# A change to a kernel

A Trainium2 kernel in Tile. Each change is traced through the code before it is run; then its result is given, and at the end why.

## The inputs

From the reference program:

~~~python
kernel_name = 'mk_adj_preln_d2_adj_512_86c548'
def setup_inputs(seed: int = 0):
    np.random.seed(seed)
    _w = jnp.asarray
    def _rec_inputs():
        import jax
        import jax.numpy as jnp
        _gk = jax.random.key(seed)
        x = -0.0003929 + 0.9999 * jax.random.normal(jax.random.fold_in(_gk, 1), (32, 512, 512), jnp.float32)
        _w = (1.0 + jnp.arange(512, dtype=jnp.float32)) ** -0.5
        _w = _w / _w.mean()
        _pij = jnp.clip(0.0078125 * _w[:, None] * _w[None, :], 0.0, 1.0)
        _a = jax.random.uniform(jax.random.fold_in(_gk, 2), (512, 512)) < _pij
        _a = jnp.logical_or(_a, jnp.eye(512, dtype=bool))
        _af = _a.astype(jnp.float32)
        _af = _af * jax.random.uniform(jax.random.fold_in(_gk, 3), (512, 512), jnp.float32, 0.05, 1)
        adj = _af
        return x, adj
    x, adj = _rec_inputs()
    def _L0_gnn_setup():
        import jax, jax.numpy as jnp
        import numpy as np
        B, N, D, O = (8, 4096, 512, 512)
        key = jax.random.key(seed)
        k1, k2, k3, k4 = jax.random.split(key, 4)
        x = jax.random.normal(k1, (B, N, D), dtype=jnp.float32)
        adj = jax.random.uniform(k2, (N, N), dtype=jnp.float32)
        weight = jax.random.normal(k3, (D, O), dtype=jnp.float32) * 0.02
        bias = jax.random.normal(k4, (O,), dtype=jnp.float32) * 0.02
        return {'x': x, 'adj': adj, 'weight': weight, 'bias': bias}
    _L0_gnn_all = _L0_gnn_setup()
    _L0_gnn_in = {k: v for k, v in _L0_gnn_all.items() if k in ('weight', 'bias', )}
    del _L0_gnn_all
    def _L1_gnn_setup():
        import jax, jax.numpy as jnp
        import numpy as np
        B, N, D, H = (4, 2048, 512, 8)
        HD = D // H
        key = jax.random.key(seed)
        ks = jax.random.split(key, 10)
        x = jax.random.normal(ks[0], (B, N, D), dtype=jnp.float32)
        adj = (jax.random.uniform(ks[1], (N, N)) < 0.1).astype(jnp.float32)
        s = 1.0 / np.sqrt(D)
        Wq = jax.random.normal(ks[2], (D, D), dtype=jnp.float32) * s
        Wk = jax.random.normal(ks[3], (D, D), dtype=jnp.float32) * s
        Wv = jax.random.normal(ks[4], (D, D), dtype=jnp.float32) * s
        Wo = jax.random.normal(ks[5], (D, D), dtype=jnp.float32) * s
        bq = jnp.zeros((D,), jnp.float32)
        bk = jnp.zeros((D,), jnp.float32)
        bv = jnp.zeros((D,), jnp.float32)
        bo = jnp.zeros((D,), jnp.float32)
        return {'x': x, 'adj': adj, 'Wq': Wq, 'bq': bq, 'Wk': Wk, 'bk': bk, 'Wv': Wv, 'bv': bv, 'Wo': Wo, 'bo': bo}
    _L1_gnn_all = _L1_gnn_setup()
    _L1_gnn_in = {k: v for k, v in _L1_gnn_all.items() if k in ('Wq', 'bq', 'Wk', 'bk', 'Wv', 'bv', 'Wo', 'bo', )}
    del _L1_gnn_all
    return {
        "x": x,
        "adj": adj,
        "L0_gnn_weight": _L0_gnn_in["weight"],
        "L0_gnn_bias": _L0_gnn_in["bias"],
        "L1_gnn_Wq": _L1_gnn_in["Wq"],
        "L1_gnn_bq": _L1_gnn_in["bq"],
        "L1_gnn_Wk": _L1_gnn_in["Wk"],
        "L1_gnn_bk": _L1_gnn_in["bk"],
        "L1_gnn_Wv": _L1_gnn_in["Wv"],
        "L1_gnn_bv": _L1_gnn_in["bv"],
        "L1_gnn_Wo": _L1_gnn_in["Wo"],
        "L1_gnn_bo": _L1_gnn_in["bo"],
    }
~~~

## The kernel

This version passes the check below.

~~~python
from contextlib import ExitStack
import concourse.bass as bass
import concourse.tile as tile
from concourse import mybir
from concourse.masks import make_identity
from concourse._compat import with_exitstack
F32 = mybir.dt.float32
I32 = mybir.dt.int32
U32 = mybir.dt.uint32
AF = mybir.ActivationFunctionType
ALU = mybir.AluOpType
AX = mybir.AxisListType
PSUM = bass.MemoryType.PSUM
DRAM = bass.MemoryType.DRAM
P = 128
HD = 64
EPS = 1e-5
NEG = 1e9
ROOM = 336, 384
@with_exitstack
def gnn_two_layers(ctx: ExitStack, tc: tile.TileContext, x, adj, w0, b0, wq, bq, wk, bk, wv, bv, wo, bo, out):
    nc = tc.nc
    B, N, D = x.shape
    C = N // P
    DC = D // P
    keep = ctx.enter_context(tc.tile_pool(name="keep", bufs=1))
    def big(name):
        return keep.tile([P, C, N], F32, name=name)
    xs, hs = [big(f"x{i}") for i in range(5)], [big(f"h0_{i}") for i in range(2)]
    adjT, yT, w0_s, sel, wvo = big("adjT"), big("yT"), big("w0_s"), big("sel"), big("wvo")
    adjT_s, w0_t, wvo_t = (keep.tile([P, 4, 2, N // 2], F32, name=n) for n in ("adjT_s", "w0_t", "wvo_t"))
    wv_s, wo_s = xs[3], xs[4]
    cvo = keep.tile([P, D], F32, name="cvo")
    cvo_c = keep.tile([P, DC], F32, name="cvo_c")
    b0_r = keep.tile([P, D], F32, name="b0_r")
    used = keep.tile([P, C], F32, name="used")
    before = keep.tile([P, C + 1], F32, name="before")
    idx = keep.tile([P, C, 8], U32, name="idx")
    flag = keep.tile([1, 1], I32, name="flag")
    ident = keep.tile([P, P], F32, name="ident")
    ones = keep.tile([P, P], F32, name="ones")
    mhalf = keep.tile([P, C], F32, name="mhalf")
    kept = dict(xs=xs, hs=hs, adjT=adjT, yT=yT, w0_s=w0_s, sel=sel, wv_s=wv_s, wo_s=wo_s, wvo=wvo, adjT_s=adjT_s, w0_t=w0_t,
                wvo_t=wvo_t, cvo=cvo, cvo_c=cvo_c, b0_r=b0_r, used=used, before=before, idx=idx, ident=ident, ones=ones, mhalf=mhalf)
    with ExitStack() as tmp, tc.manual_schedule():
        look = tmp.enter_context(tc.tile_pool(name="look", bufs=1))
        small = tmp.enter_context(tc.tile_pool(name="small0", bufs=4))
        ps_l = tmp.enter_context(tc.tile_pool(name="ps_l", bufs=1, space=PSUM))
        adj_s, mask = (look.tile([P, C, N], F32, name=n) for n in ("adj_s", "mask"))
        part = look.tile([P, D], F32, name="part")
        wt = [look.tile([P, DC, D], F32, name=f"wt{i}") for i in range(2)]
        bt = [look.tile([P, DC], F32, name=f"bt{i}") for i in range(2)]
        bv_c = look.tile([P, DC], F32, name="bv_c")
        wvT = yT
        def rows(w, c, n):
            return w.rearrange("(c p) o -> p c o", p=P)[:, c:c + n, :]
        for i, (t, w, c) in enumerate([(wv_s, wv, 0)] + [(wo_s, wo, c) for c in range(DC)] +
                                      [(wv_s, wv, c) for c in range(1, DC)]):
            (nc.sync, nc.scalar)[i % 2].dma_start(t[:, c:c + 1, :], rows(w, c, 1))
        for t, w in ((adj_s, adj), (xs[0], x[0])):
            for c in (0, 2):
                nc.sync.dma_start(t[:, c:c + 2, :], rows(w, c, 2))
        for t, w in [(wt[0], wq), (wt[1], wk), (w0_s, w0)] + [(xs[1], x[1])] * (B > 1):
            nc.sync.dma_start(t, rows(w, 0, C))
        make_identity(nc, ident)
        nc.gpsimd.memset(ones, 1.0)
        nc.gpsimd.memset(mhalf, -0.5)
        for t, v in ((bv_c, bv), (bt[0], bq), (bt[1], bk)):
            nc.gpsimd.dma_start(t, v.rearrange("(c p) -> p c", p=P))
        first = look.tile([P, 1], F32, name="first")
        nc.scalar.activation(first, ones[:, 0:1], AF.Relu)
        def transposed(t, dst):
            pts = [ps_l.tile([P, C, P], F32, name=f"pt{m}") for m in range(C)]
            for c in range(C):
                for m in range(C):
                    nc.tensor.transpose(pts[m][:, c, :], t[:, c, m * P:(m + 1) * P], ident)
                if c % 2 == 1:
                    yield
            for m in range(C):
                nc.scalar.copy(dst[:, m, :], pts[m].rearrange("p c q -> p (c q)"))
            yield
        def turn(i):
            pt = ps_l.tile([P, C, P], F32, name=f"pt{i}")
            for j in range(DC):
                nc.tensor.transpose(pt[:, j, :], wv_s[:, i, j * P:(j + 1) * P], ident)
            (nc.scalar.copy, nc.scalar.copy, nc.vector.tensor_copy, nc.vector.tensor_copy)[i](
                wvT[:, :, i * P:(i + 1) * P], pt)
        def scale(c):
            nc.scalar.activation(mask[:, c, :], adj_s[:, c, :], AF.Copy, bias=-1.0)
            nc.scalar.activation(mask[:, c, :], mask[:, c, :], AF.Copy, scale=NEG)
        norms = [Norm(nc, small, mhalf, xs[0], hs[0], [0, 1]), Norm(nc, small, mhalf, xs[0], hs[0], [2, 3])]
        top = look.tile([P, C, 8], F32, name="top")
        def peaks(c):
            nc.vector.max(top[:, c, :], mask[:, c, :])
            nc.vector.tensor_scalar(sel[:, c, :], mask[:, c, :], top[:, c, 0:1], None, op0=ALU.is_equal)
        def bias_part(j):
            if j == 0:
                nc.vector.tensor_scalar_mul(part, wo_s[:, 0, :], bv_c[:, 0:1])
            else:
                nc.vector.scalar_tensor_tensor(part, wo_s[:, j, :], bv_c[:, j:j + 1], part, op0=ALU.mult, op1=ALU.add)
        flips = transposed(adj_s, adjT)
        idle = ps_l.tile([P, C, P], F32, name="pt3")
        for i in range(14):
            nc.tensor.transpose(idle[:, i % C, :], ident, ident)
        turn(0)
        later = {(0, 2): 1, (1, 0): 2, (1, 2): 3}
        for i in range(DC):
            ps = ps_l.tile([P, D], F32, name="mm", bufs=2)
            for j in range(DC):
                if (i, j) in later:
                    turn(later[i, j])
                nc.tensor.matmul(ps, wvT[:, j, i * P:(i + 1) * P], wo_s[:, j, :], start=(j == 0), stop=(j == DC - 1))
            if i == 0:
                for j in range(DC):
                    bias_part(j)
            if i == 1:
                next(flips)
                peaks(0)
                peaks(1)
            if i == 2:
                next(flips)
                for n in (0, 1):
                    norms[0].stats(n)
                norms[0].power()
                for v, r in ((b0, b0_r), (bo, cvo)):
                    nc.gpsimd.dma_start(r, bass.AP(tensor=v.tensor, offset=v.offset, ap=[[0, P], [1, D]]))
                norms[1].stats(0)
                norms[0].offset()
                norms[1].stats(1)
                norms[1].power()
            nc.scalar.copy(wvo[:, i, :].rearrange("p (c q e) -> p q c e", q=4, c=4),
                           ps.rearrange("p (q c e) -> p q c e", q=4, c=4))
            if i < 2:
                scale(2 * i)
                scale(2 * i + 1)
            if i == 2:
                next(flips)
                norms[0].relu(0)
                norms[0].relu(1)
                peaks(2)
                norms[1].offset()
                peaks(3)
                norms[1].relu(0)
                norms[1].relu(1)
        both = look.tile([P, N], F32, name="both")
        nc.vector.tensor_add(both, sel[:, 0, :], sel[:, 1, :])
        for c in range(2, C):
            nc.vector.tensor_add(both, both, sel[:, c, :])
        gap = look.tile([P, C], F32, name="gap")
        nc.vector.tensor_sub(gap, top[:, :, 0], top[:, :, 1])
        least = look.tile([P, 1], F32, name="least")
        nc.vector.tensor_reduce(least, gap, AX.X, ALU.min)
        for i in range(4):
            sum_b(nc, adjT_s, adjT, i)
        sums = look.tile([P, 4], F32, name="sums")
        few = ps_l.tile([P, 4, C], F32, name="few")
        many = ps_l.tile([P, 4, C], F32, name="many")
        count, need, sure = (look.tile([P, 1], F32, name=n) for n in ("count", "need", "sure"))
        def squares(i):
            nc.scalar.activation(bt[i], bt[i], AF.Square, accum_out=sums[:, 2 * i + 1:2 * i + 2])
            nc.scalar.activation(wt[i], wt[i], AF.Square, accum_out=sums[:, 2 * i:2 * i + 1])
        def decide():
            nc.vector.tensor_reduce(count, many[:, 0, :], AX.X, ALU.add)
            fits = look.tile([P, 1], F32, name="fits")
            nc.vector.tensor_scalar(fits, count, float(ROOM[0]), None, op0=ALU.is_le)
            nc.vector.tensor_scalar(count, count, float(ROOM[1]), fits, op0=ALU.is_le, op1=ALU.add)
            nc.vector.tensor_reduce(need, many[:, 1, :], AX.X, ALU.add)
            nc.vector.tensor_scalar(need, need, 130.0, 1000.0, op0=ALU.mult, op1=ALU.add)
            nc.vector.tensor_tensor(sure, least, need, ALU.is_gt)
            nc.vector.tensor_mul(sure, sure, count)
        for d in range(DC):
            ps = ps_l.tile([P, N], F32, name="mm", bufs=2)
            for m in range(C):
                if d == 2 and m == 1:
                    nc.tensor.matmul(many[:, 0, :], ones, used, start=True, stop=True)
                    nc.tensor.matmul(many[:, 1, :], ones, sums, start=True, stop=True)
                if d == 3 and m == 2:
                    nc.tensor.matmul(few[0:1, 1, 0:1], sure, ones[:, 0:1], start=True, stop=True)
                if d == 3 and m == 0:
                    bias = ps_l.tile([P, D], F32, name="pt0")
                    nc.tensor.matmul(bias, ones, part, start=True, stop=True)
                nc.tensor.matmul(ps, hs[0][:, m, d * P:(d + 1) * P], adjT[:, m, :], start=(m == 0), stop=(m == C - 1))
            if d == 0:
                squares(0)
            nc.scalar.copy(yT[:, d, 0:N // 2 if d == 3 else N], ps[:, 0:N // 2 if d == 3 else N])
            if d == 0:
                squares(1)
                for m in range(C):
                    nc.tensor.matmul(few[:, 0, m:m + 1], both[:, m * P:(m + 1) * P], ones[:, 0:1],
                                     start=True, stop=True)
                if B > 1:
                    norms.append(Norm(nc, small, mhalf, xs[1], hs[1], range(C)))
                    norms[2].stats(0)
                nc.vector.tensor_scalar_min(used, few[:, 0, :], 1.0)
                if B > 1:
                    for c in range(1, C):
                        norms[2].stats(c)
                    norms[2].power()
                for i in range(2):
                    sum_b(nc, w0_t, w0_s, i)
                if B > 1:
                    norms[2].offset()
            if d == 2:
                decide()
                nc.vector.memset(before[:, 0:1], 0.0)
                for m in range(1, C + 1):
                    nc.vector.tensor_add(before[:, m:m + 1], before[:, m - 1:m], many[:, 0, m - 1:m])
                for c in (0, 1):
                    nc.vector.max_index(idx[:, c, :], top[:, c, :], mask[:, c, :])
                for i in range(3):
                    sum_a(nc, wvo_t, wvo, i)
        nc.vector.tensor_copy(flag, few[0:1, 1, 0:1])
        for c in (2, 3):
            nc.vector.max_index(idx[:, c, :], top[:, c, :], mask[:, c, :])
        nc.vector.tensor_copy(yT[:, 3, N // 2:N], ps[:, N // 2:N])
        nc.vector.tensor_add(cvo, bias, cvo)
        nc.vector.tensor_mul(part.rearrange("p (c q e) -> p c q e", q=4, c=4),
                             cvo.rearrange("p (q c e) -> p c q e", q=4, c=4),
                             ident.rearrange("p (q e) -> p q e", q=4).unsqueeze(1).broadcast_to([P, 4, 4, 32]))
        nc.vector.tensor_reduce(cvo_c, part.rearrange("p (c n) -> p c n", c=DC), AX.X, ALU.add)
        if B > 1:
            for c in range(C):
                norms[2].relu(c)
        for c in range(C):
            nc.vector.tensor_add(xs[0][:, c, :], xs[0][:, c, :], b0_r)
    single = nc.values_load(flag[0:1, 0:1])
    with tc.If(single > 2 * P - 1) as cmp:
        single_path(tc, x, wv, bv, wo, bo, out, kept, ROOM[0])
    with cmp.Else():
        with tc.If(single > P - 1) as cmp2:
            single_path(tc, x, wv, bv, wo, bo, out, kept, ROOM[1])
        with cmp2.Else():
            general_path(tc, x, adj, wq, bq, wk, bk, wv, bv, wo, bo, out, kept)
def blk(t, chunks, cols, half=256):
    return t[:, 2 * chunks:2 * chunks + 2, cols * half:(cols + 1) * half]
def sum_a(nc, s, t, i):
    a11, a12, a21, a22 = blk(t, 0, 0), blk(t, 1, 0), blk(t, 0, 1), blk(t, 1, 1)
    if i == 0:
        nc.vector.tensor_add(s[:, 0], a21, a22)
    elif i == 1:
        nc.vector.tensor_sub(s[:, 1], s[:, 0], a11)
    elif i == 2:
        nc.vector.tensor_sub(s[:, 2], a11, a21)
    else:
        nc.vector.tensor_sub(s[:, 3], a12, s[:, 1])
def sum_b(nc, s, t, i, half=256):
    b11, b12, b21, b22 = blk(t, 0, 0, half), blk(t, 0, 1, half), blk(t, 1, 0, half), blk(t, 1, 1, half)
    if i == 0:
        nc.vector.tensor_sub(s[:, 0], b12, b11)
    elif i == 1:
        nc.vector.tensor_sub(s[:, 1], b22, s[:, 0])
    elif i == 2:
        nc.vector.tensor_sub(s[:, 2], b22, b12)
    else:
        nc.vector.tensor_sub(s[:, 3], b21, s[:, 1])
class Norm:
    def __init__(self, nc, small, mhalf, src, dst, chunks):
        self.nc, self.small, self.mhalf = nc, small, mhalf
        self.src, self.dst, self.chunks = src, dst, chunks
        n = len(chunks)
        self.mv = small.tile([P, n, nc.vector.BN_AGGR_DIM], F32, name="mv")
        self.rstd = small.tile([P, n], F32, name="rstd")
        self.off = small.tile([P, n], F32, name="off")
    def stats(self, i):
        st = self.small.tile([P, self.nc.vector.BN_STATS_DIM], F32, name="st")
        self.nc.vector.bn_stats(st, self.src[:, self.chunks[i], :])
        self.nc.vector.bn_aggr(self.mv[:, i, :], st)
    def power(self):
        n = len(self.chunks)
        ve = self.small.tile([P, n], F32, name="ve")
        self.nc.vector.tensor_scalar_add(ve, self.mv[:, :, 1], EPS)
        self.nc.gpsimd.tensor_tensor(self.rstd, ve, self.mhalf[:, 0:n], ALU.pow)
    def offset(self):
        self.nc.vector.scalar_tensor_tensor(self.off, self.mv[:, :, 0], -1.0, self.rstd, op0=ALU.mult, op1=ALU.mult)
    def relu(self, i, blocks=False):
        c = self.chunks[i]
        dst, src = self.dst[:, c, :], self.src[:, c, :]
        if blocks:
            dst = dst.rearrange("p (q c e) -> p c q e", q=4, c=4)
            src = src.rearrange("p (c q e) -> p c q e", q=4, c=4)
        self.nc.scalar.activation(dst, src, AF.Relu,
                                  bias=self.off[:, i:i + 1], scale=self.rstd[:, i:i + 1])
@with_exitstack
def single_path(ctx: ExitStack, tc: tile.TileContext, x, wv, bv, wo, bo, out, kept, room):
    nc = tc.nc
    B, N, D = x.shape
    C, DC = N // P, D // P
    HALF, WIDE = N // 2, room // 2
    S = (room + 31) // 32
    (xs, hs, adjT, yT, w0_s, sel, wvo, adjT_s, w0_t, wvo_t, cvo, cvo_c, b0_r, used, before, idx, ident, ones,
     mhalf) = (kept[k] for k in ("xs", "hs", "adjT", "yT", "w0_s", "sel", "wvo", "adjT_s", "w0_t", "wvo_t", "cvo",
                                 "cvo_c", "b0_r", "used", "before", "idx", "ident", "ones", "mhalf"))
    consts = ctx.enter_context(tc.tile_pool(name="consts", bufs=1))
    work = ctx.enter_context(tc.tile_pool(name="work", bufs=1))
    small = ctx.enter_context(tc.tile_pool(name="small", bufs=4))
    ps_m = ctx.enter_context(tc.tile_pool(name="ps_m", bufs=6, space=PSUM))
    ps_t = ctx.enter_context(tc.tile_pool(name="ps_t", bufs=2, space=PSUM))
    dram = ctx.enter_context(tc.tile_pool(name="dram", bufs=3, space=DRAM))
    X, H0 = {0: xs[0], 1: xs[1]}, {0: hs[0], 1: hs[1]}
    PUT, H0S, H1, HS, HC, HT, HTS, Z, ZT, ZR = {}, {}, {}, {}, {}, {}, {}, {}, {}, {}
    def load_x(b):
        X[b] = xs[b % 5]
        for c in range(C):
            nc.sync.dma_start(X[b][:, c, :], x[b, c * P:(c + 1) * P, :])
    def product(a, sa, bt, sb, take, half=HALF):
        def gemm(bank, lhs, rhs, first):
            for m in range(2):
                for k in range(2):
                    nc.tensor.matmul(bank[:, m, 0:half], lhs[:, k, m * P:(m + 1) * P], rhs[:, k, :],
                                     start=(first and m == 0 and k == 0), stop=(k == 1), skip_group_check=True)
        u, v, w = None, None, None
        for piece in ("p1", "p5", "u2", "c11", "c22", "c12", "c21"):
            if piece == "p1":
                u = bank = ps_m.tile([P, 2, HALF], F32, name="mm")
                gemm(u, blk(a, 0, 0), blk(bt, 0, 0, half), True)
            elif piece == "p5":
                v = bank = ps_m.tile([P, 2, HALF], F32, name="mm")
                gemm(v, sa[:, 0], sb[:, 0], True)
            elif piece == "u2":
                bank = u
                gemm(u, sa[:, 1], sb[:, 1], False)
            elif piece == "c11":
                w = bank = ps_m.tile([P, 2, HALF], F32, name="mm")
                gemm(w, blk(a, 1, 0), blk(bt, 1, 0, half), True)
            elif piece == "c22":
                bank = u
                gemm(u, sa[:, 2], sb[:, 2], False)
            elif piece == "c12":
                bank = v
                gemm(v, sa[:, 3], blk(bt, 1, 1, half), False)
            else:
                bank = u
                gemm(u, blk(a, 1, 1), sb[:, 3], False)
            meanwhile = yield
            for f in meanwhile or ():
                f()
            take(piece, bank[:, :, 0:half])
    PLACE = {"p1": (0, 0), "p5": (1, 1), "u2": (0, 1), "c11": (0, 0), "c22": (1, 1), "c12": (0, 1), "c21": (1, 0)}
    def take_new(t):
        def take(piece, bank):
            dst = blk(t, *PLACE[piece])
            if piece in ("c11", "c22", "c12"):
                nc.vector.tensor_add(dst, bank, dst)
            else:
                nc.scalar.copy(dst, bank)
        return take
    def take_z(t):
        def take(piece, bank):
            i, k = PLACE[piece]
            dst = blk(t, i, k, WIDE)
            if piece in ("c11", "c22", "c12"):
                nc.vector.tensor_add(dst, bank, dst)
            else:
                for m in range(2):
                    nc.scalar.activation(dst[:, m, :], bank[:, m, :], AF.Identity,
                                         bias=cvo_c[:, 2 * i + m:2 * i + m + 1])
        return take
    def take_onto(t):
        def take(piece, bank):
            dst = blk(t, *PLACE[piece])
            nc.vector.tensor_add(dst, bank, dst)
        return take
    dest = consts.tile([P, C], I32, name="dest")
    place = consts.tile([P, C], I32, name="place")
    pos = consts.tile([P, C], F32, name="pos")
    yTs = sel.rearrange("p c (a n) -> p c a n", a=2)
    num = ctx.enter_context(tc.tile_pool(name="num", bufs=1))
    upper = num.tile([P, P], F32, name="upper")
    other = num.tile([P, C], F32, name="other")
    gap = num.tile([P, 1], F32, name="gap")
    def number_rows():
        counts = ps_t.tile([P, DC, P], F32, name="pt")
        nc.tensor.matmul(counts[:, 1, 0:C], upper, used, start=True, stop=True)
        nc.tensor.matmul(counts[:, 2, 0:1], upper, ones[:, 0:1], start=True, stop=True)
        nc.vector.tensor_add(pos, counts[:, 1, 0:C], before[:, 0:C])
        for m in range(C):
            nc.vector.tensor_scalar(other[:, m:m + 1], counts[:, 2, 0:1], float(m * P), before[:, C:C + 1],
                                    op0=ALU.add, op1=ALU.add)
        nc.vector.tensor_sub(other, other, pos)
        nc.vector.tensor_sub(pos, pos, other)
        nc.vector.tensor_mul(pos, pos, used)
        nc.vector.tensor_add(pos, pos, other)
        nc.vector.tensor_copy(dest, pos)
    def places():
        table = dram.tile([N, 1], I32, name="table", bufs=1)
        nc.sync.dma_start(table.rearrange("(c p) o -> p (c o)", p=P), dest)
        return table
    def look_up(table):
        for c in range(C):
            nc.gpsimd.indirect_dma_start(
                out=place[:, c:c + 1], out_offset=None, in_=table,
                in_offset=bass.IndirectOffsetOnAxis(ap=idx[:, c, 0:1], axis=0))
    def norm(src, dst, chunks):
        return Norm(nc, small, mhalf, src, dst, chunks)
    def ln0(b):
        H0[b] = hs[b % 2]
        return norm(X[b], H0[b], range(C))
    def add_b0(b, c):
        nc.vector.tensor_add(X[b][:, c, :], X[b][:, c, :], b0_r)
    def h0_sum(b, i):
        if i == 0:
            H0S[b] = work.tile([P, 4, 2, HALF], F32, name="h0s")
        sum_a(nc, H0S[b], H0[b], i)
    def yT_sum(b, i):
        sum_a(nc, yTs, yT, i)
    def aggregate(b):
        return product(H0[b], H0S[b], adjT, adjT_s, take_new(yT))
    def layer0(b):
        return product(yT, yTs, w0_s, w0_t, take_onto(X[b]))
    def layer0_rows(b):
        for c in range(C):
            bank = ps_m.tile([P, D], F32, name="mm")
            for d in range(DC):
                nc.tensor.matmul(bank, yT[:, d, c * P:(c + 1) * P], w0_s[:, d, :], start=(d == 0), stop=(d == DC - 1))
            for f in (yield) or ():
                f()
            nc.vector.tensor_add(X[b][:, c, :], bank, X[b][:, c, :])
    def put_h(b, c):
        if c == 0:
            HS[b] = dram.tile([N, D], F32, name="hs")
        if b == B - 1:
            nc.sync.dma_start(HS[b].rearrange("(c p) d -> p c d", p=P)[:, c:c + 2, :], H1[b][:, c:c + 2, :])
            return
        for i in range(c, c + 2):
            stored = nc.gpsimd.indirect_dma_start(
                out=HS[b], out_offset=bass.IndirectOffsetOnAxis(ap=dest[:, i:i + 1], axis=0),
                in_=H1[b][:, i, :], in_offset=None)
            nc.gpsimd.memset(gap, 0.0)
            for other_rows in PUT.setdefault(b, []):
                tc.declare_no_dep(stored.ins, other_rows.ins, reason="other rows")
            PUT[b].append(stored)
    def get_h(b):
        HC[b] = work.tile([P, S, P], F32, name="hc")
        rows = HS[b].rearrange("(s j) (q f) -> q j s f", j=32, q=4)
        for q in range(4):
            load = nc.sync.dma_start(HC[b][32 * q:32 * q + 32, :, :], rows[q][:, 0:S, :])
            for stored in PUT[b]:
                tc.add_manual_dep(load.ins, stored.ins.name, mybir.DependencyInfo(
                    mybir.DependencyClass.Sync, mybir.DependencyReason.DATA), reason="all rows")
    def get_all(b):
        for c in range(C):
            nc.gpsimd.indirect_dma_start(
                out=hs[0][:, c, :], out_offset=None, in_=HS[b],
                in_offset=bass.IndirectOffsetOnAxis(ap=idx[:, c, 0:1], axis=0))
    def transpose_all(r):
        pt = ps_t.tile([P, DC, P], F32, name="pt")
        for d in range(DC):
            nc.tensor.transpose(pt[:, d, :], hs[0][:, r, d * P:(d + 1) * P], ident)
        nc.scalar.copy(hs[1][:, :, r * P:(r + 1) * P], pt)
    def add_cvo(b, c):
        nc.vector.tensor_add(X[b][:, c, :], X[b][:, c, :], cvo)
    def layer1_rows(b):
        for r in range(C):
            bank = ps_m.tile([P, D], F32, name="mm")
            for d in range(DC):
                if d == 2 and r + 1 < C:
                    transpose_all(r + 1)
                nc.tensor.matmul(bank, hs[1][:, d, r * P:(r + 1) * P], wvo[:, d, :], start=(d == 0), stop=(d == DC - 1))
            x_r = X[b][:, r, :].rearrange("p (q c e) -> p q c e", q=4, c=4)
            nc.vector.tensor_add(x_r, bank.rearrange("p (c q e) -> p q c e", q=4, c=4), x_r)
            nc.sync.dma_start(out[b, r * P:(r + 1) * P, :], X[b][:, r, :])
            for i in range(2):
                add_z(B - 3 + r // 2, 2 * (r % 2) + i, nc.sync if r < 2 else nc.scalar)
    def transpose_h(b, r):
        if r == 0:
            HT[b] = adjT[:, :, 0:32 * S] if b == B - 2 else work.tile([P, DC, 32 * S], F32, name="hT")
        s0, s1 = 4 * r, min(4 * r + 4, S)
        nc.vector.transpose(HT[b][:, :, 32 * s0:32 * s1].rearrange("p c (s j) -> p s c j", j=32),
                            HC[b][:, s0:s1, :].rearrange("p s (c e) -> p s c e", c=4))
    def hT_sum(b, i):
        if i == 0:
            HTS[b] = adjT_s[:, :, :, 0:WIDE] if b == B - 2 else work.tile([P, 4, 2, WIDE], F32, name="hTs")
        sum_b(nc, HTS[b], HT[b], i, WIDE)
    def layer1(b):
        ZT[b] = work.tile([P, DC, 32 * S], F32, name="h0s" if b == B - 2 else "zs")
        if room < 32 * S:
            nc.gpsimd.memset(ZT[b][:, :, room:32 * S], 0.0)
        return product(wvo, wvo_t, HT[b], HTS[b], take_z(ZT[b]), WIDE)
    def put_z(b, s0, s1):
        if b not in Z:
            Z[b] = dram.tile([32 * S, D], F32, name="z")
            ZR[b] = work.tile([P, S, P], F32, name="hc" if b == B - 2 else "zr")
        nc.vector.transpose(ZR[b][:, s0:s1, :].rearrange("p s (c e) -> p s c e", c=4),
                            ZT[b][:, :, 32 * s0:32 * s1].rearrange("p c (s j) -> p s c j", j=32))
        rows = Z[b].rearrange("(s j) (q f) -> q j s f", j=32, q=4)
        for q in range(4):
            eng = nc.scalar if q > 1 and (b, s0) == (B - 2, 0) else nc.sync
            eng.dma_start(rows[q][:, s0:s1, :], ZR[b][32 * q:32 * q + 32, s0:s1, :])
    def finish(b):
        for c in range(C):
            nc.gpsimd.indirect_dma_start(
                out=X[b][:, c, :], out_offset=None, in_=Z[b],
                in_offset=bass.IndirectOffsetOnAxis(ap=place[:, c:c + 1], axis=0), compute_op=ALU.add)
    late_z = {B - 3: sel, B - 2: yT}
    def fetch(b):
        for c in range(C):
            nc.gpsimd.indirect_dma_start(
                out=late_z[b][:, c, :], out_offset=None, in_=Z[b],
                in_offset=bass.IndirectOffsetOnAxis(ap=place[:, c:c + 1], axis=0))
    def add_z(b, c, eng):
        nc.vector.tensor_add(X[b][:, c, :], late_z[b][:, c, :], X[b][:, c, :])
        eng.dma_start(out[b, c * P:(c + 1) * P, :], X[b][:, c, :])
    def store(b):
        for c in range(C):
            nc.sync.dma_start(out[b, c * P:(c + 1) * P, :], X[b][:, c, :])
    def run(steps, work_by_step):
        if steps is None:
            for todo in work_by_step:
                for f in todo:
                    f()
            return
        next(steps)
        for todo in work_by_step:
            try:
                steps.send(todo)
            except StopIteration:
                return
    with tc.manual_schedule():
        nc.gpsimd.affine_select(out=upper, in_=ones, compare_op=ALU.is_ge, fill=0.0, base=-1,
                                pattern=[[1, P]], channel_multiplier=-1)
        for b in range(B + 1):
            todo = [[] for _ in range(21)]
            def put(batch, step, f, *args):
                if 0 <= batch < B:
                    todo[step].append(lambda: f(batch, *args))
            put(b - 2, 15 if b == B - 1 else 1, fetch if b > B - 2 else finish)
            if b < 2:
                put(b + 2, 2 * b, load_x)
            if b > 0:
                put(b + 3, 15, load_x)
            for i, step in enumerate((0, 1, 2, 3) if b != 1 else (1, 2, 3, 4)):
                put(b + 1, step, h0_sum, i)
            put(b - 2, 14 if b == B - 1 else 0, put_z, 0, 6)
            if b == B - 1:
                put(b - 2, 13, put_z, 6, S)
            for r, step in enumerate((10, 11, 12) if b in (1, B - 1) else (5, 7, 8) if b < B else ()):
                put(b - 1, step, transpose_h, r)
            for c, step in enumerate((1, 3, 9, 12) if b == 0 else (9, 10, 11, 12) if b == B - 2 else (14, 15, 17, 19)):
                put(b + 1, step, add_b0, c)
            if b < B:
                H1[b] = work.tile([P, C, D], F32, name="h1")
                halves = [norm(X[b], H1[b], [0, 1]), norm(X[b], H1[b], [2, 3])]
            put(b, 6 if b > 0 else 2, lambda b: halves[0].stats(0))
            put(b, 6 if b > 0 else 2, lambda b: halves[0].stats(1))
            put(b, 6 if b > 0 else 2, lambda b: halves[0].power())
            put(b, 7 if b > 0 else 3, lambda b: halves[1].stats(0))
            put(b, 7 if b > 0 else 3, lambda b: halves[0].offset())
            put(b, 10 if b == B - 1 else 8 if b > 0 else 7, lambda b: halves[0].relu(0, b < B - 1))
            put(b, 8 if b > 0 else 7, lambda b: halves[1].stats(1))
            put(b, 8 if b > 0 else 7, lambda b: halves[1].power())
            put(b, 10 if b == B - 1 else 9 if b > 0 else 7, lambda b: halves[0].relu(1, b < B - 1))
            put(b, 10 if b == B - 1 else 9, put_h, 0)
            put(b, 9 if b > 0 else 8, lambda b: halves[1].offset())
            put(b, 10 if b > 0 else 9, lambda b: halves[1].relu(0, b < B - 1))
            put(b, 10, lambda b: halves[1].relu(1, b < B - 1))
            put(b, 11, put_h, 2)
            if b < B - 1:
                put(b - 2, 12, store)
            if b < B - 1:
                put(b, 16, get_h)
            else:
                put(b, 13, get_all)
                for c in range(C):
                    put(b, 15 + c, add_cvo, c)
            for i, step in enumerate((12, 13, 13, 14) if b in (1, B - 1) else (11, 11, 12, 12) if b < B else ()):
                put(b - 1, step, hT_sum, i)
            for i, step in enumerate((13, 13, 13, 14) if b in (0, B - 2) else (14, 15, 16, 18)):
                put(b + 1, step, yT_sum, i)
            if b < B and b != B - 2:
                put(b - 1, 20, put_z, 6, S)
            ahead = []
            put(b + 2, 8, lambda b: ahead.append(ln0(b)))
            for c, step in enumerate((9, 10, 13, 13) if b > 0 else (8, 9, 10, 11)):
                put(b + 2, step, lambda b, c: ahead[0].stats(c), c)
            put(b + 2, 14 if b > 0 else 11, lambda b: ahead[0].power())
            put(b + 2, 17 if b > 0 else 12, lambda b: ahead[0].offset())
            for c, step in enumerate((17, 18, 19, 20) if b > 0 else (12, 13, 14, 14)):
                put(b + 2, step, lambda b, c: ahead[0].relu(c), c)
            if b == 0:
                put(0, 1, lambda b: number_rows())
                for i in (2, 3):
                    put(0, 12, lambda b, i: sum_b(nc, w0_t, w0_s, i), i)
                todo[3] += todo[4] + todo[5] + todo[6]
                run(layer0_rows(0), todo[0:4])
            if b == B - 1:
                put(b, 18, lambda b: transpose_all(0))
            if b == 1:
                tables = []
                put(1, 0, lambda b: tables.append(places()))
                put(1, 16, lambda b: look_up(tables[0]))
                put(1, 5, lambda b: sum_a(nc, wvo_t, wvo, 3))
            if 0 < b < B:
                run(layer0(b), todo[0:7])
            elif b == B:
                run(None, todo[0:7])
            run(aggregate(b + 1) if b + 1 < B else layer1(b - 2) if b < B else None, todo[7:14])
            run(layer1(b - 1) if 0 < b < B and b != B - 2 else None, todo[14:21])
        layer1_rows(B - 1)
@with_exitstack
def general_path(ctx: ExitStack, tc: tile.TileContext, x, adj, wq, bq, wk, bk, wv, bv, wo, bo, out, kept):
    nc = tc.nc
    B, N, D = x.shape
    H = D // HD
    C = N // P
    DC = D // P
    assert N == 512 and D == 512 and DC == H // 2
    xs, hs, adjT, yT, w0_s, mask, wv_s, wo_s, h1s, b0_r, ident = (
        kept[k] for k in ("xs", "hs", "adjT", "yT", "w0_s", "sel", "wv_s", "wo_s", "wvo", "b0_r", "ident"))
    consts = ctx.enter_context(tc.tile_pool(name="consts", bufs=1))
    work = ctx.enter_context(tc.tile_pool(name="work", bufs=2))
    small = ctx.enter_context(tc.tile_pool(name="small", bufs=5))
    ps_s = ctx.enter_context(tc.tile_pool(name="ps_s", bufs=4, space=PSUM))
    ps_t = ctx.enter_context(tc.tile_pool(name="ps_t", bufs=2, space=PSUM))
    ps_m = ctx.enter_context(tc.tile_pool(name="ps_m", bufs=2, space=PSUM))
    X = {}
    def load_x(b):
        X[b] = xs[b % 3]
        for c in range(C):
            nc.sync.dma_start(X[b][:, c, :], x[b, c * P:(c + 1) * P, :])
    def load_w(w, name):
        t = kept[name].rearrange("p a b n -> p a (b n)")
        nc.sync.dma_start(t, w.rearrange("(c p) o -> p c o", p=P))
        return t
    def load_row(v, t):
        nc.gpsimd.dma_start(t, bass.AP(tensor=v.tensor, offset=v.offset, ap=[[0, P], [1, D]]))
        return t
    def load_col(v, name):
        t = consts.tile([P, DC], F32, name=name)
        nc.gpsimd.dma_start(t, v.rearrange("(c p) -> p c", p=P))
        return t
    load_x(0)
    nc.scalar.dma_start(mask, adj.rearrange("(c p) m -> p c m", p=P))
    wq_s, bq_c = load_w(wq, "adjT_s"), load_col(bq, "bq_c")
    wk_s, bk_c = load_w(wk, "w0_t"), load_col(bk, "bk_c")
    bv_r, bo_r = load_row(bv, kept["cvo"]), load_row(bo, consts.tile([P, D], F32, name="bo_r"))
    mhalf = consts.tile([P, 1], F32, name="mhalf")
    nc.gpsimd.memset(mhalf, -0.5)
    for c in range(C):
        nc.vector.tensor_scalar(mask[:, c, :], mask[:, c, :], 1.0, NEG, op0=ALU.subtract, op1=ALU.mult)
    def norm_relu(src, dst):
        st = small.tile([P, nc.vector.BN_STATS_DIM], F32, name="st")
        nc.vector.bn_stats(st, src)
        mv = small.tile([P, nc.vector.BN_AGGR_DIM], F32, name="mv")
        nc.vector.bn_aggr(mv, st)
        ve = small.tile([P, 1], F32, name="ve")
        nc.vector.tensor_scalar_add(ve, mv[:, 1:2], EPS)
        rstd = small.tile([P, 1], F32, name="rstd")
        nc.gpsimd.tensor_tensor(rstd, ve, mhalf, ALU.pow)
        nc.vector.tensor_scalar(dst, src, mv[:, 0:1], 0.0, op0=ALU.subtract, op1=ALU.max)
        nc.scalar.activation(dst, dst, AF.Copy, scale=rstd)
    H0, YT, H1, H1T, Q, K, V, OT = {}, {}, {}, {}, {}, {}, {}, {}
    def ln0(b, c):
        if c == 0:
            H0[b] = hs[0]
        norm_relu(X[b][:, c, :], H0[b][:, c, :])
        nc.gpsimd.tensor_add(X[b][:, c, :], X[b][:, c, :], b0_r)
    def aggregate(b, d):
        if d == 0:
            YT[b] = hs[1]
        ps = ps_m.tile([P, N], F32, name="mm")
        for m in range(C):
            nc.tensor.matmul(ps, H0[b][:, m, d * P:(d + 1) * P], adjT[:, m, :], start=(m == 0), stop=(m == C - 1))
        nc.scalar.copy(YT[b][:, d, :], ps)
    def layer0(b, c):
        ps = ps_m.tile([P, D], F32, name="mm")
        for d in range(DC):
            nc.tensor.matmul(ps, YT[b][:, d, c * P:(c + 1) * P], w0_s[:, d, :], start=(d == 0), stop=(d == DC - 1))
        nc.vector.tensor_add(X[b][:, c, :], ps, X[b][:, c, :])
        H1[b, c] = h1s[:, c, :]
        norm_relu(X[b][:, c, :], H1[b, c])
        nc.gpsimd.tensor_add(X[b][:, c, :], X[b][:, c, :], bo_r)
    def transpose_h(b, c):
        if c == 0:
            H1T[b] = hs[1]
        pt = ps_t.tile([P, DC, P], F32, name="pt")
        for d in range(DC):
            nc.tensor.transpose(pt[:, d, :], H1[b, c][:, d * P:(d + 1) * P], ident)
        nc.vector.tensor_copy(H1T[b][:, :, c * P:(c + 1) * P], pt)
    def query(b, o):
        if o == 0:
            Q[b] = work.tile([P, DC, N], F32, name="q")
        ps = ps_m.tile([P, N], F32, name="mm")
        for d in range(DC):
            nc.tensor.matmul(ps, wq_s[:, d, o * P:(o + 1) * P], H1T[b][:, d, :], start=(d == 0), stop=(d == DC - 1))
        nc.vector.tensor_scalar(Q[b][:, o, :], ps, bq_c[:, o:o + 1], HD ** -0.5, op0=ALU.add, op1=ALU.mult)
    def key(b, o):
        if o == 0:
            K[b] = work.tile([P, DC, N], F32, name="k")
        ps = ps_m.tile([P, N], F32, name="mm")
        for d in range(DC):
            nc.tensor.matmul(ps, wk_s[:, d, o * P:(o + 1) * P], H1T[b][:, d, :], start=(d == 0), stop=(d == DC - 1))
        nc.scalar.activation(K[b][:, o, :], ps, AF.Identity, bias=bk_c[:, o:o + 1])
    def value(b, c):
        if c == 0:
            V[b] = work.tile([P, C, D], F32, name="v")
        ps = ps_m.tile([P, D], F32, name="mm")
        for d in range(DC):
            nc.tensor.matmul(ps, H1T[b][:, d, c * P:(c + 1) * P], wv_s[:, d, :], start=(d == 0), stop=(d == DC - 1))
        nc.vector.tensor_add(V[b][:, c, :], ps, bv_r)
    E, PT = {}, {}
    STEPS = C * H // 4
    TILES = [(0, 0), (0, 1), (1, 0), (1, 1)]
    def where(g):
        b, r = divmod(g, STEPS)
        p, r = divmod(r, C // 2)
        return b, p, 2 * r
    def scores(g):
        b, p, c0 = where(g)
        tiles = []
        for dc, s in TILES:
            c, rows = c0 + dc, slice(s * HD, (s + 1) * HD)
            ps = ps_s.tile([P, N], F32, name="s")
            nc.tensor.matmul(ps, Q[b][rows, p, c * P:(c + 1) * P], K[b][rows, p, :], start=True, stop=True)
            tiles.append(ps)
        for (dc, s), ps in zip(TILES, tiles):
            e = work.tile([P, N], F32, name="e", bufs=7)
            nc.vector.tensor_add(e, ps, mask[:, c0 + dc, :])
            nmax = small.tile([P, 1], F32, name="nmax")
            nc.vector.tensor_reduce(nmax, e, AX.X, ALU.max, negate=True)
            rs = small.tile([P, 1], F32, name="rs")
            nc.scalar.activation(e, e, AF.Exp, bias=nmax, accum_out=rs)
            ri = small.tile([P, 1], F32, name="ri")
            nc.vector.reciprocal(ri, rs)
            nc.vector.tensor_scalar_mul(e, e, ri)
            E[g, dc, s] = e
    def transpose_p(g, dc, s):
        b, p, c0 = where(g)
        c = c0 + dc
        if c == 0:
            PT[b, p, s] = work.tile([P, C, N], F32, name="pT", bufs=2)
        e = E.pop((g, dc, s))
        pt = ps_t.tile([P, C, P], F32, name="pt")
        for k in range(C):
            nc.tensor.transpose(pt[:, k, :], e[:, k * P:(k + 1) * P], ident)
        nc.scalar.copy(PT[b, p, s][:, :, c * P:(c + 1) * P], pt)
    def attend(b, p):
        if p == 0:
            OT[b] = yT
        ps = ps_m.tile([P, N], F32, name="mm")
        for k in range(C):
            for s in range(2):
                h = 2 * p + s
                nc.tensor.matmul(ps[s * HD:(s + 1) * HD, :], V[b][:, k, h * HD:(h + 1) * HD], PT[b, p, s][:, k, :],
                                 start=(k == 0), stop=(k == C - 1))
        nc.scalar.copy(OT[b][:, p, :], ps)
    def project(b, c):
        ps = ps_m.tile([P, D], F32, name="mm")
        for d in range(DC):
            nc.tensor.matmul(ps, OT[b][:, d, c * P:(c + 1) * P], wo_s[:, d, :], start=(d == 0), stop=(d == DC - 1))
        nc.vector.tensor_add(X[b][:, c, :], ps, X[b][:, c, :])
        nc.sync.dma_start(out[b, c * P:(c + 1) * P, :], X[b][:, c, :])
    plan = {}
    def at(first, piece, ahead, n=4):
        for i in range(n):
            plan.setdefault(divmod(first + i, 4), []).append((piece, ahead, i))
    at(0, aggregate, 1)
    at(4, project, -1)
    at(8, lambda b, i: load_x(b), 2, n=1)
    at(8, layer0, 1)
    at(14, transpose_h, 1)
    at(18, query, 1)
    at(22, key, 1)
    at(26, value, 1)
    at(20, ln0, 2)
    for c in range(C):
        ln0(0, c)
    if B > 1:
        load_x(1)
    for piece in (aggregate, layer0, transpose_h, query, key, value):
        for i in range(4):
            piece(0, i)
    if B > 1:
        for c in range(C):
            ln0(1, c)
    for g in range(B * STEPS + STEPS):
        b, r = divmod(g, STEPS)
        if b < B:
            scores(g)
        for slot, tile_ in enumerate(TILES):
            done = g - 1
            if 0 <= done < B * STEPS:
                transpose_p(done, *tile_)
            for piece, ahead, i in plan.get((r, slot), ()):
                if (b < B and 0 <= b + ahead < B) or (b == B and ahead == -1):
                    piece(b + ahead, i)
        done = g - 1
        if 0 <= done < B * STEPS and done % (C // 2) == C // 2 - 1:
            attend(*where(done)[:2])
_INS = ["x", "adj", "L0_gnn_weight", "L0_gnn_bias", "L1_gnn_Wq", "L1_gnn_bq", "L1_gnn_Wk", "L1_gnn_bk",
        "L1_gnn_Wv", "L1_gnn_bv", "L1_gnn_Wo", "L1_gnn_bo"]
_OUTS = [((32, 512, 512), "float32")]
def kernel(**inputs):
    import numpy as _np
    import concourse.bacc as _bacc
    import concourse.tile as _tile
    from concourse import mybir as _mybir
    from concourse.bass_utils import run_bass_kernel_spmd as _run
    nc = _bacc.Bacc("TRN2", target_bir_lowering=False, num_devices=1)
    arrays, args = {}, []
    for name in _INS:
        a = _np.ascontiguousarray(inputs[name])
        arrays[f"in_{name}_dram"] = a
        args.append(nc.dram_tensor(f"in_{name}_dram", a.shape, _mybir.dt.from_np(a.dtype), kind="ExternalInput").ap())
    for i, (shape, dtype) in enumerate(_OUTS):
        dt = _mybir.dt.from_np(_np.dtype(dtype))
        args.append(nc.dram_tensor(f"out_{i}_dram", shape, dt, kind="ExternalOutput").ap())
    with _tile.TileContext(nc) as tc:
        gnn_two_layers(tc, *args)
    r = _run(nc, [arrays], core_ids=[0])
    got = tuple(r.results[0][f"out_{i}_dram"] for i in range(len(_OUTS)))
    return got[0]
~~~

## The check

Each version is built for the chip and then run in the instruction-level simulator with its race detector on. The run must end, and the outputs must be finite and agree with the reference within bounds. A version can fail by a data race, a semaphore race, a deadlock, NaN or inf, wrong values, a read of memory that it has not written, or a refusal by the build. The simulator fills memory that was never written with NaN and refuses most reads of bytes that still belong to an earlier tile. Tile gives a tile its slot at its first write; tiles of one tag take their slots in the order in which the code first writes them, while other ready work may be reordered; a deadlock over slots is found when the kernel is built.

## Change 1, to the kernel above

~~~diff
--- before.py
+++ after.py
@@ -65,8 +65,6 @@
         make_identity(nc, ident)
         nc.gpsimd.memset(ones, 1.0)
         nc.gpsimd.memset(mhalf, -0.5)
-        for t, v in ((bv_c, bv), (bt[0], bq), (bt[1], bk)):
-            nc.gpsimd.dma_start(t, v.rearrange("(c p) -> p c", p=P))
         first = look.tile([P, 1], F32, name="first")
         nc.scalar.activation(first, ones[:, 0:1], AF.Relu)
         def transposed(t, dst):
@@ -100,9 +98,11 @@
                 nc.vector.scalar_tensor_tensor(part, wo_s[:, j, :], bv_c[:, j:j + 1], part, op0=ALU.mult, op1=ALU.add)
         flips = transposed(adj_s, adjT)
         idle = ps_l.tile([P, C, P], F32, name="pt3")
-        for i in range(14):
+        for i in range(20):
             nc.tensor.transpose(idle[:, i % C, :], ident, ident)
         turn(0)
+        for i in range(4):
+            nc.tensor.transpose(idle[:, i % C, :], ident, ident)
         later = {(0, 2): 1, (1, 0): 2, (1, 2): 3}
         for i in range(DC):
             ps = ps_l.tile([P, D], F32, name="mm", bufs=2)
@@ -110,9 +110,6 @@
                 if (i, j) in later:
                     turn(later[i, j])
                 nc.tensor.matmul(ps, wvT[:, j, i * P:(i + 1) * P], wo_s[:, j, :], start=(j == 0), stop=(j == DC - 1))
-            if i == 0:
-                for j in range(DC):
-                    bias_part(j)
             if i == 1:
                 next(flips)
                 peaks(0)
@@ -124,6 +121,8 @@
                 norms[0].power()
                 for v, r in ((b0, b0_r), (bo, cvo)):
                     nc.gpsimd.dma_start(r, bass.AP(tensor=v.tensor, offset=v.offset, ap=[[0, P], [1, D]]))
+                for d, r in ((bv_c, bv), (bt[0], bq), (bt[1], bk)):
+                    nc.gpsimd.dma_start(d, r.rearrange("(c p) -> p c", p=P))
                 norms[1].stats(0)
                 norms[0].offset()
                 norms[1].stats(1)
@@ -152,6 +151,8 @@
         nc.vector.tensor_reduce(least, gap, AX.X, ALU.min)
         for i in range(4):
             sum_b(nc, adjT_s, adjT, i)
+        for j in range(DC):
+            bias_part(j)
         sums = look.tile([P, 4], F32, name="sums")
         few = ps_l.tile([P, 4, C], F32, name="few")
         many = ps_l.tile([P, 4, C], F32, name="many")
@@ -182,7 +183,7 @@
                 nc.tensor.matmul(ps, hs[0][:, m, d * P:(d + 1) * P], adjT[:, m, :], start=(m == 0), stop=(m == C - 1))
             if d == 0:
                 squares(0)
-            nc.scalar.copy(yT[:, d, 0:N // 2 if d == 3 else N], ps[:, 0:N // 2 if d == 3 else N])
+            nc.scalar.copy(yT[:, d, :], ps)
             if d == 0:
                 squares(1)
                 for m in range(C):
@@ -210,10 +211,9 @@
                 for i in range(3):
                     sum_a(nc, wvo_t, wvo, i)
         nc.vector.tensor_copy(flag, few[0:1, 1, 0:1])
+        nc.vector.tensor_add(cvo, bias, cvo)
         for c in (2, 3):
             nc.vector.max_index(idx[:, c, :], top[:, c, :], mask[:, c, :])
-        nc.vector.tensor_copy(yT[:, 3, N // 2:N], ps[:, N // 2:N])
-        nc.vector.tensor_add(cvo, bias, cvo)
         nc.vector.tensor_mul(part.rearrange("p (c q e) -> p c q e", q=4, c=4),
                              cvo.rearrange("p (q c e) -> p c q e", q=4, c=4),
                              ident.rearrange("p (q e) -> p q e", q=4).unsqueeze(1).broadcast_to([P, 4, 4, 32]))
@@ -484,7 +484,7 @@
                             ZT[b][:, :, 32 * s0:32 * s1].rearrange("p c (s j) -> p s c j", j=32))
         rows = Z[b].rearrange("(s j) (q f) -> q j s f", j=32, q=4)
         for q in range(4):
-            eng = nc.scalar if q > 1 and (b, s0) == (B - 2, 0) else nc.sync
+            eng = nc.scalar if q > 1 and b == B - 2 else nc.sync
             eng.dma_start(rows[q][:, s0:s1, :], ZR[b][32 * q:32 * q + 32, s0:s1, :])
     def finish(b):
         for c in range(C):
@@ -583,7 +583,7 @@
                 todo[3] += todo[4] + todo[5] + todo[6]
                 run(layer0_rows(0), todo[0:4])
             if b == B - 1:
-                put(b, 18, lambda b: transpose_all(0))
+                put(b, 19, lambda b: transpose_all(0))
             if b == 1:
                 tables = []
                 put(1, 0, lambda b: tables.append(places()))
~~~

### Trace

1. Hunks in order.
 - (a) The gpsimd loads of `bv_c`, `bt[0]`, `bt[1]` leave the head.
 - (b) The idle transposes into `idle` (tag `pt3`) go from 14 to 20, with 4 more after `turn(0)`.
 - (c) `bias_part` leaves i == 0 of the wvo loop.
 - (d) The three loads return at i == 2, with loop names `d, r`.
 - (e) `bias_part` is issued after the four `sum_b(nc, adjT_s, ...)`.
 - (f) The ScalarE copy into `yT[:, d, :]` is full width for every d.
 - (g) The VectorE copy of `yT[:, 3, N // 2:N]` is gone, and the `cvo` add moves before the last `max_index` pair.
 - (h) `put_z` for batch B-2 uses the scalar queue for q = 2, 3 in both column pieces.
 - (i) `transpose_all(0)` moves from step 18 to 19.

2. Loads (a, d): who fills `bv_c` and `bt` before their reads? `bv_c` is read only in `bias_part`, now after the whole wvo loop. `bt[i]` is read in `squares(i)` at d == 0 of the aggregate loop. Both reads come after the i == 2 issue in program order, so Tile records read-after-write on them and waits for the completion. The bytes are a [128, 4] tile from a 512-vector, as before. An earlier read would be of memory not yet written; none exists in the printed lines.

3. Names in (d): `for d, r in ((bv_c, bv), ...)` gives d the destination and r the DRAM vector, and the call is `dma_start(d, r.rearrange(...))`. Does rebinding `d` or `r` hurt anything? Before the next `for d in range(DC)` neither is used: the rest of the i body uses `i`, `ps`, `norms`; `transposed`, `turn`, `peaks` and `scale` hold their own names. `bv` itself is not rebound, so the paths receive the real argument.

4. Gpsimd order in (d): `norms[0].power()` (waits for VectorE `ve`), loads of `b0_r` and `cvo`, three new loads, `norms[1].power()`. Could VectorE wait for something behind its own later work? VectorE waits for the rstd of `norms[0]` in `norms[0].offset()`, issued before those loads; for the rstd of `norms[1]` at `norms[1].offset()`, whose `ve` precedes it. The loads wait for no compute result, as their destinations are fresh tiles. `bias_part` waits for `bv_c` later still. Every wait points backward in program order, so there is no cycle.

5. Idle transposes (b): `idle[:, i % C, :]` for i = 0..19 covers columns 0, 1, 2, 3 five times; the extra four cover each once. The tile is [128, 4, 128] fp32 = 2 KiB, one bank. Its next same-tag tenants are `turn(3)` at (i, j) = (1, 2), then `pts[3]` in `transposed` at the first `next(flips)`. The extra writes come before (1, 2), so the slot order stays idle, turn(3), pts[3]. Does `turn(0)` in between conflict? It takes `pt0`, another bank, and its ScalarE copy reads `pt0` while PE writes `pt3`: different banks, no collision. Nobody reads `idle`, and fp32 transposes from `ident` are the form already in use. PSUM banks: pt0..pt3 4, `mm` 2, `few` 1, `many` 1, total 8, unchanged.

6. Does the has_written state matter for `idle`? `turn(3)` is made of transposes and later `pt` tiles are transposes too; `bias` in `pt0` starts with `start=True`, which clears the bank's bits. Closed.

7. `part` (c, e): its first writer is `bias_part(0)`, `tensor_scalar_mul(part, wo_s[:, 0, :], ...)`; j = 1..3 accumulate in place. Is `wo_s` = `xs[4]` still intact? In the setup only its load writes it; x goes to `xs[0]` and `xs[1]`, and `load_x` into xs[4] is in `single_path`, batch 4, later. The reader is `matmul(bias, ones, part, ...)` at d == 3, m == 0, after all four parts in program order. The later overwrite of `part` by `tensor_mul` follows that matmul, and its operand `cvo` already depends on `bias`. In-place VectorE read-after-write is covered by Tile's semaphores.

8. `yT` (f, g): d = 0, 1, 2 wrote all 512 columns before; at d == 3 ScalarE now writes columns 0..511, where VectorE wrote 256..511 earlier. No column is left unwritten. The source `ps` has been finished by m = 3 with `stop`. `wvT` is `yT`: the old readers are the wvo matmuls, all traced before d == 0, so write-after-read is tracked. One reader of the bank instead of two engines only removes an ordering point.

9. `cvo` (g): `tensor_add(cvo, bias, cvo)` has one PSUM input and one SBUF input, legal. `bias` comes from d == 3, m == 0, `cvo` from the gpsimd load at i == 2. The moved `max_index` calls touch `idx`, `top`, `mask`, disjoint from `cvo`. `flag` is still copied from `few[0:1, 1, 0:1]`, written at d == 3, m == 2.

10. `put_z` (h): batch B-2 = 30 is called twice. At b = 31, `put(b - 1, 20, put_z, 6, S)`; at b = 32, step 0, `put_z(30, 0, 6)`. The condition already held for the second; only the first is new. Its trip: q = 0, 1 on sync, q = 2, 3 on scalar, sources `ZR[32q:32q+32, 6:S, :]`, disjoint rows. The scalar DMAs wait for the VectorE transpose of `ZT[:, :, 192:32*S]`, which needs pieces in columns ≥ WIDE = 168 or 192: u2, c22, c12, all taken by step 19, plus the memset of the pad. The piece outstanding is c21, `PLACE` (1, 0), columns 0..WIDE-1, not read here. ScalarE then performs `take("c21")`, whose bank was computed before; the blocking transpose does not depend on it. No cycle. Is `fetch(30)` ordered? It reads `Z[30]` at b = 32 step 1, after all eight DMAs in trace order; queues give no order, but Tile waits for each recorded writer's completion, scalar's included.

11. `transpose_all(0)` (i): does step 19 still run, and before use? At b = 31 `run(layer1(30), todo[14:21])` has seven yields, so steps 14..20 all run, 19 after the c12 gemm. `get_all(31)` at 13 wrote `hs[0]`. `hs[1]` was `H0[31]`, last read by aggregate(31) at b = 30. The first reader of `hs[1][:, :, 0:128]` is `layer1_rows(31)`, after b = 32. Its `ps_t` slot rotates among two, with prior tenants evacuated. PE's c21 gemm queued behind it waits for the gather, which needs earlier stores.

12. Weighing: the changes reorder work without moving a read ahead of its writer. The riskiest new access is the `bv_c` read in `bias_part`, closed by the load at i == 2 ahead of it; next comes the scalar-queue store of `ZR` at step 20, closed by c21's column range and Tile's waits. The forecast is a pass, with small residual doubt about DMA tracking over two queues.

Verdict before the run: it passes the check (chance of passing: 94 in 100).

### Result

The version passed the check. It also gave the right result on a Trainium2 chip.

## Why change 1 passed

A near version read memory that it had not written, or went out of bounds:

~~~text
RuntimeError: Attempt to read data for sbuf tensor mv_126 (id: 40) accessed memory that's uninitialized
~~~

From that version to this one:

~~~diff
--- before.py
+++ after.py
@@ -122,6 +122,6 @@
                 for v, r in ((b0, b0_r), (bo, cvo)):
                     nc.gpsimd.dma_start(r, bass.AP(tensor=v.tensor, offset=v.offset, ap=[[0, P], [1, D]]))
-            for t, v in ((bv_c, bv), (bt[0], bq), (bt[1], bk)):
-                nc.gpsimd.dma_start(t, v.rearrange("(c p) -> p c", p=P))
+                for d, r in ((bv_c, bv), (bt[0], bq), (bt[1], bk)):
+                    nc.gpsimd.dma_start(d, r.rearrange("(c p) -> p c", p=P))
                 norms[1].stats(0)
                 norms[0].offset()
~~~

The easiest break is the placement of the reinstated loads inside the wvo loop. In the passing version `for d, r in ((bv_c, bv), ...)` stands within `if i == 2:`, after `norms[0].stats(n)` and `norms[0].power()`, and its body is only the DMA. The norm calls after it therefore run once, with the statistics of `norms[0]` already written.

The near version has that header one level further left. This ends `if i == 2:`, and the norm lines that follow, at the body's indentation, become part of the load loop. They run for every i, three times each. On the first trip of i == 0, `norms[0].offset()` reads `self.mv[:, :, 0]` although `norms[0].stats(n)` runs only at i == 2. The message reports an uninitialized read of `mv_126`, likely the `mv` of `norms[0]`; it does not print the reading instruction. `norms[1]` is not exposed in this way, because `stats(0)` and `stats(1)` precede its `power()` on that trip.

The deciding rule comes from the code and the message: a tile must be written before it is read. The later readers of the loaded vectors are also safe, since `bias_part` and `squares` both stand after the wvo loop. The near version on a chip is not run.

The trace in hindsight. Steps 2 and 4 decided it: the loads at i == 2 precede `bias_part` and `squares`, and the norm calls around them keep backward waits. Step 4 placed `norms[0].power()` before the loads but did not trace `mv` from `stats` to `offset`, the read that broke in the near version.
Step 10 is false in one place: it says the transpose needs "u2, c22, c12". `PLACE` puts four pieces in the second column half: p5 and c22 at (1, 1), u2 and c12 at (0, 1). p5 is taken at step 15, so the conclusion stands.
The pass settles the closing doubt about the two queues for this input's run; the simulator and the chip both gave the right result. No step rested on a left-out line.

To carry over. When loads are moved into a conditional block of an unrolled Python loop, check by indentation which following statements end up in the new loop or outside the condition, then run the first trip and confirm that each tile read there has been written.
